# A change to a kernel

A Trainium2 kernel in raw Bass. Each change is traced through the code before it is run; then its result is given, and at the end why.

## The inputs

From the reference program:

~~~python
kernel_name = 'mk_seq_preln_d2_jaxref_r8_33eab3'
~~~

The reference program's inputs, by name, type and shape:

~~~text
L0_attn_X: float32 [4, 512, 256]
L0_attn_ln_g: float32 [256]
L0_attn_ln_b: float32 [256]
L0_attn_Wq: float32 [256, 256]
L0_attn_bq: float32 [256]
L0_attn_Wk: float32 [256, 256]
L0_attn_bk: float32 [256]
L0_attn_Wv: float32 [256, 256]
L0_attn_bv: float32 [256]
L0_attn_Wo: float32 [256, 256]
L0_attn_bo: float32 [256]
L0_ffn_gate_W_packed: int32 [2048, 128]
L0_ffn_gate_scales: float32 [2048, 8]
L0_ffn_up_W_packed: int32 [2048, 128]
L0_ffn_up_scales: float32 [2048, 8]
L0_ffn_down_W_packed: int32 [256, 1024]
L0_ffn_down_scales: float32 [256, 64]
L1_attn_Wq: float32 [256, 256]
L1_attn_bq: float32 [256]
L1_attn_Wk: float32 [256, 256]
L1_attn_bk: float32 [256]
L1_attn_Wv: float32 [256, 256]
L1_attn_bv: float32 [256]
L1_attn_Wo: float32 [256, 256]
L1_attn_bo: float32 [256]
L1_ffn_gate_w: float32 [64, 256]
L1_ffn_w_gate_up: float32 [64, 352, 256]
L1_ffn_w_down: float32 [64, 256, 176]
L1_ffn_ws_gate_up: float32 [704, 256]
L1_ffn_ws_down: float32 [256, 352]
~~~

## The kernel

This version passes the check below. Parts that the changes do not touch are left out, as marked.

~~~python
from contextlib import ExitStack
import numpy as np
import concourse.bass as bass
from concourse import mybir
F32 = mybir.dt.float32
F32R = mybir.dt.float32r
BF16 = mybir.dt.bfloat16
I32 = mybir.dt.int32
U32 = mybir.dt.uint32
ALU = mybir.AluOpType
ACT = mybir.ActivationFunctionType
AX_X = mybir.AxisListType.X
P = 128
D = 256
T = 2048
S = 512
B = T // S
CT = 4
CHUNK = CT * P
NCH = T // CHUNK
KD = D // P
NTT = T // P
LN_EPS = 1e-5
NEG = -1e30
class Scope:
    def __init__(self, nc, ctx, tag):
        self.nc, self.ctx, self.tag = nc, ctx, tag
    def sbuf(self, name, shape, dt=F32):
        return self.ctx.enter_context(self.nc.sbuf_tensor(f"{self.tag}_{name}", shape, dt))
    def psum(self, name, shape, dt=F32):
        return self.ctx.enter_context(self.nc.psum_tensor(f"{self.tag}_{name}", shape, dt))
    def sem(self, name):
        return self.ctx.enter_context(self.nc.semaphore(f"{self.tag}_{name}"))
def make_constants(nc, x_dram, x_sb, ident, ident_bf, mask_q):
    with ExitStack() as ctx:
        s = Scope(nc, ctx, "const")
        x_loaded, filled, shaped = s.sem("x_loaded"), s.sem("filled"), s.sem("shaped")
        block = ctx.enter_context(nc.Block())
        @block.sync
        def _(sp):
            for c in range(NCH):
                sp.dma_start(x_sb[:, c * CT:(c + 1) * CT, :],
                             x_dram[c].rearrange("(i p) d -> p i d", p=P)).then_inc(x_loaded, 16)
            sp.wait_ge(x_loaded, 16 * NCH)
        @block.gpsimd
        def _(pool):
            for t in (ident, ident_bf, mask_q):
                pool.memset(t[:, :], 0.0).then_inc(filled, 1)
            pool.wait_ge(filled, 3)
            for t in (ident, ident_bf):
                pool.affine_select(out=t[:, :], in_=t[:, :], compare_op=ALU.not_equal, fill=1.0, base=0,
                                   pattern=[[-1, P]], channel_multiplier=1).then_inc(shaped, 1)
            pool.affine_select(out=mask_q[:, :], in_=mask_q[:, :], compare_op=ALU.is_ge, fill=NEG, base=0,
                               pattern=[[-1, P]], channel_multiplier=1).then_inc(shaped, 1)
            pool.wait_ge(shaped, 3)
# ... lines 56 to 63 left out
class NormStats:
    def __init__(self, s, n=CT, tag=""):
        self.n = n
        self.stats = s.sbuf(f"stats{tag}", [P, n, 6])
        self.mv = s.sbuf(f"mv{tag}", [P, n, 2])
        self.var = s.sbuf(f"var{tag}", [P, n])
        self.inv = s.sbuf(f"inv{tag}", [P, n])
        self.root = s.sbuf(f"root{tag}", [P, n])
        self.tmp = s.sbuf(f"tmp{tag}", [P, n])
        self.rstd = s.sbuf(f"rstd{tag}", [P, n])
        self.inv_done = s.sem(f"inv_done{tag}")
        self.root_done = s.sem(f"root_done{tag}")
    def mean(self, i):
        return self.mv[:, i, 0:1]
    def on_vector(self, dve, tile, turn=0):
# ... lines 79 to 96 left out
    def on_scalar(self, act, turn=0):
# ... lines 98 to 101 left out
def project_qkv(nc, tag, x_sb, ident, w, affine, q_dram, k_dram, v_dram, heads, pitch):
    hd = D // heads
    with ExitStack() as ctx:
# ... lines 105 to 136 left out
        block = ctx.enter_context(nc.Block())
        NQ = 2 * KD
        @block.sync
        def _(sp):
# ... lines 141 to 162 left out
        def _(pool):
            pool.memset(vs[:, :, :], 0.0).then_inc(v_columns_set, 1)
            pool.wait_ge(v_columns_set, 1)
            for i in range(CT):
                pool.memset(v4[:, i, :, hd:hd + 1], 1.0).then_inc(v_columns_set, 1)
        @block.vector
        def _(dve):
# ... lines 170 to 191 left out
            def body(c, more):
# ... lines 193 to 195 left out
                for n in range(NQ):
                    j, m = n // KD, n % KD
                    dve.wait_ge(hi_done, c * NQ + n + 1)
                    dve.scalar_tensor_tensor(out=lo[:, j, m, :], in0=ps_qk[:, n, :], scalar=bqk[:, j, m:m + 1],
                                             in1=hi[:, j, m, :], op0=ALU.add, op1=ALU.subtract).then_inc(lo_done, 1)
                wait(dve, v_stored, c * 16)
                for b in range(2):
                    dve.wait_ge(v_done, c * 2 + b + 1)
                    dve.tensor_tensor(v4[:, 2 * b:2 * b + 2, :, 0:hd],
                                      ps_v[:, b, :, :].rearrange("p i (h c) -> p i h c", c=hd),
                                      bv[:, :].rearrange("p (h c) -> p h c", c=hd).unsqueeze(1)
                                      .to_broadcast([P, 2, heads, hd]), ALU.add).then_inc(v_written, 1)
# ... lines 208 to 213 left out
        def _(act):
# ... lines 215 to 238 left out
        def _(pe):
            def turn(c):
# ... lines 241 to 273 left out
class Unit:
    def __init__(self, t, c):
        self.t, self.c = t, c
        self.n = t * SLOTS + c
        self.slot = c % SLOTS
        self.turn = t + c // SLOTS
    def plus(self, d):
        return Unit(self.t, self.c + d)
    def exists(self):
        return not isinstance(self.n, int) or 0 <= self.n < UNITS
def attention(nc, tag, ident, ident_bf, mask_q, q_dram, k_dram, v_dram, att_dram,
# ... lines 285 to 289 left out
    rows = hu * pitch
    last_part = len(parts) - 1
    n_loads = sum(len(q) + len(k) for q, k in parts)
    with ExitStack() as ctx:
# ... lines 294 to 327 left out
        block = ctx.enter_context(nc.Block())
        def loop(eng, body):
            for u in range(-1, SLOTS):
                body(Unit(0, u))
            with eng.Fori(1, UNITS // SLOTS - 1) as t:
                for c in range(SLOTS):
                    body(Unit(t, c))
            for u in range(UNITS - SLOTS, UNITS + 2):
                body(Unit(0, u))
# ... lines 337 to 350 left out
        def _(sp):
# ... lines 352 to 365 left out
            def load_maxima(u):
# ... lines 367 to 369 left out
                for r in range(2):
                    sp.dma_start(qs[last_part][u.slot][NEG_ROW + r:NEG_ROW + r + 1, :, :].bitcast(F32),
                                 neg_t[r * nt:(r + 1) * nt, :]).then_inc(neg_loaded[u.slot], 16)
# ... lines 373 to 394 left out
        def set_rows(eng, stacks, is_k, z):
            stack, zeroed = stacks[last_part][z], zero_rows_set[z]
            ins = eng.memset(stack[64:P, :, :].bitcast(F32), 0.0)
            if is_k:
                ins.then_inc(zeroed, 1)
                eng.wait_ge(zeroed, 1)
# ... lines 401 to 405 left out
        def _(pool):
            set_rows(pool, qs, 0, 0)
            for z in range(1, SLOTS):
                set_rows(pool, qs, 0, z)
                set_rows(pool, ks, 1, z)
            def mask(u):
                if not u.exists():
                    return
                for n in range(nx):
                    pool.wait_ge(exp_done, u.n * nx + n + 1)
                    pool.sem_inc(exp_seen, 1)
                    diagonal = pt[:, 2 * n:2 * n + 2, 0:P]
                    pool.affine_select(out=diagonal, in_=diagonal, compare_op=ALU.is_ge, fill=0.0, base=0,
                                       pattern=[[0, 2], [1, P]], channel_multiplier=-1).then_inc(masked, 1)
            if causal:
                loop(pool, lambda u: mask(u.plus(-1)))
        @block.tensor
        def _(pe):
            def scores_q(u, step, part):
# ... lines 425 to 431 left out
                if step == 0 and part == 0:
                    pe.wait_ge(qk_loaded[z], (u.turn + 1) * 16 * n_loads)
                of_step = len(groups[step])
                for n in range((part * of_step + 1) // 2, ((part + 1) * of_step + 1) // 2):
                    g = group(step, n)
                    wait(pe, max_done, u.n * ng + g - 1)
                    bank = (u.c * ng + g) % 2
# ... lines 439 to 449 left out
            def scores_k(u, j, part):
# ... lines 451 to 453 left out
                if j == 0 and part == 0:
                    pe.wait_ge(neg_loaded[z], (u.turn + 1) * 32)
# ... lines 456 to 464 left out
            def values(u, j):
# ... lines 466 to 468 left out
                if j == 0:
                    pe.wait_ge(v_loaded[z], (u.turn + 1) * 16)
# ... lines 471 to 488 left out
            def turn_maxima(u):
# ... lines 490 to 493 left out
                pe.transpose(ps_tr[0:2 * nt, 0:P], neg[:, :, :].bitcast(F32).rearrange("p r n -> p (r n)"),
                             ident[:, :]).then_inc(neg_turned, 1)
# ... lines 496 to 516 left out
        def _(act):
# ... lines 518 to 532 left out
            def copy_maxima(u):
# ... lines 534 to 537 left out
                if w.exists():
                    act.wait_ge(neg_loaded[w.slot], (w.turn + 1) * 32)
# ... lines 540 to 551 left out
        def _(dve):
# ... lines 553 to 561 left out
            def split_maxima(u):
                if not u.exists():
                    return
                dve.drain()
                wait(dve, neg_turned, u.n)
                dve.tensor_scalar(neg[:, 0, :], mx[:, :, :].rearrange("p h i -> p (h i)"), -1.0, None, ALU.mult)
                dve.drain()
# ... lines 569 to 571 left out
                dve.drain()
            def normalize(u):
# ... lines 574 to 579 left out
                dve.drain()
                dve.tensor_tensor(att[:, :, :].rearrange("p i (h c) -> p i h c", c=hd), out[:, :, :, 0:hd],
                                  rsum[:, :, :, :].to_broadcast([P, CT, hu, hd]), ALU.mult).then_inc(normalized, 1)
# ... lines 583 to 592 left out
def project_out(nc, tag, x_sb, ident, wo, bo, att_dram, decoder=None, n_decoded=0, xn_all=None):
    with ExitStack() as ctx:
# ... lines 595 to 598 left out
        at = [s.sbuf(f"at{z}", [P, CT, D]) for z in range(2)]
        att_t = [s.sbuf(f"att_t{z}", [P, KD, CHUNK]) for z in range(2)]
        ps_t = s.psum("ps_t", [P, 2, KD, CHUNK])
        ps_y = s.psum("ps_y", [P, CT, S])
        weights_loaded = s.sem("weights_loaded")
        loaded = [s.sem(f"loaded{z}") for z in range(2)]
# ... lines 605 to 608 left out
        added = s.sem("added")
        block = ctx.enter_context(nc.Block())
        @block.sync
        def _(sp):
            def load(c):
                sp.dma_start(at[c % 2][:, :, :], att_dram[c * CHUNK:(c + 1) * CHUNK, :]
                             .rearrange("(i p) f -> p i f", p=P)).then_inc(loaded[c % 2], 16)
            load(0)
            sp.dma_start(b[:, :], bo.partition_broadcast(P)).then_inc(weights_loaded, 16)
            sp.dma_start(w[:, :, :], wo.rearrange("(k p) n -> p k n", p=P)).then_inc(weights_loaded, 16)
            load(1)
            for n in range(max(NCH - 2, n_decoded)):
                if n < n_decoded:
                    decoder.load(sp, n)
                if n < NCH - 2:
                    sp.wait_ge(turned, n + 1)
                    load(n + 2)
        @block.gpsimd
        def _(pool):
            pool.wait_ge(weights_loaded, 32)
            for i in range(NTT):
                pool.tensor_tensor(x_sb[:, i, :], x_sb[:, i, :], b[:, :], ALU.add).then_inc(biased, 1)
            for n in range(n_decoded):
                decoder.multiply(pool, n)
        @block.tensor
        def _(pe):
            def turn(c):
                pe.wait_ge(loaded[c % 2], 16 * (c // 2) + 16)
# ... lines 637 to 644 left out
            for c in range(NCH):
# ... lines 646 to 648 left out
                for i in range(CT):
                    wait(pe, added, (c - 1) * CT + i + 1)
# ... lines 651 to 655 left out
        def _(act):
            def copy(c):
                act.wait_ge(turned, c + 1)
                wait(act, made, (c - 1) * CT)
                act.activation(att_t[c % 2][:, :, :], ps_t[:, c % 2, :, :], ACT.Copy).then_inc(copied, 1)
            copy(0)
            for n in range(max(NCH, n_decoded)):
                if n + 1 < NCH:
                    copy(n + 1)
                if n < n_decoded:
                    decoder.halve(act, n)
                    decoder.convert(act, n)
                if ns and n < NCH:
                    ns.on_scalar(act, n)
        @block.vector
        def _(dve):
            if decoder:
                decoder.set_table(dve)
            for c in range(NCH):
                if c < n_decoded:
                    decoder.look_up(dve, c)
                for i in range(CT):
                    dve.wait_ge(biased, c * CT + i + 1)
                    dve.wait_ge(made, c * CT + i + 1)
                    dve.tensor_tensor(x_sb[:, c * CT + i, :], x_sb[:, c * CT + i, :], ps_y[:, i, 0:D], ALU.add)\
                        .then_inc(added, 1)
                if ns:
                    dve.drain()
                    ns.on_vector(dve, lambda i: x_sb[:, c * CT + i, :], c)
                    for i in range(CT):
                        t = c * CT + i
                        dve.tensor_scalar(xn_all[:, t, :], x_sb[:, t, :], ns.mean(i), ns.rstd[:, i:i + 1],
                                          ALU.subtract, ALU.mult)
            for n in range(NCH, n_decoded):
                decoder.look_up(dve, n)
def mlp(nc, tag, x_sb, ident, w_gate, w_up, w_down, sizes, func, xn_all=None, on_sync=None, on_gpsimd=None,
        on_vector=None, decoder=None, n_decoded=0, first=None, split=False):
    nm = len(sizes)
    starts = [sum(sizes[:m]) for m in range(nm)]
    with ExitStack() as ctx:
# ... lines 696 to 705 left out
        ps_y = s.psum("ps_y", [P, 2, S])
# ... lines 707 to 715 left out
        added = s.sem("added")
        block = ctx.enter_context(nc.Block())
# ... lines 718 to 731 left out
        def _(dve):
# ... lines 733 to 735 left out
            def norm(c):
                wait(dve, turned, c)
                for i in range(CT):
# ... lines 739 to 743 left out
                    dve.tensor_scalar(xn[:, i:i + 1, :], x_sb[:, tile, :], ns.mean(i), ns.rstd[:, i:i + 1],
                                      ALU.subtract, ALU.mult).then_inc(normed, 1)
# ... lines 746 to 750 left out
            def body(c, more):
# ... lines 752 to 770 left out
                for i in range(CT):
                    dve.wait_ge(made, c * CT + i + 1)
                    tile = x_sb[:, bass.ds(c * CT + i, 1), :]
                    dve.tensor_tensor(tile, tile, ps_y[:, i % 2, 0:D].unsqueeze(1), ALU.add).then_inc(added, 1)
# ... lines 775 to 781 left out
        def _(act):
# ... lines 783 to 806 left out
        def _(pe):
            def turn(c):
# ... lines 809 to 814 left out
            def body(c, more):
# ... lines 816 to 831 left out
                for i in range(CT):
                    wait(pe, added, c * CT + i - 1)
# ... lines 834 to 842 left out
class Decoder:
    def __init__(self, s, codes, scales, out, order):
        self.codes, self.scales, self.out, self.order = codes, scales, out, order
        self.n = len(order)
        self.code = [s.sbuf(f"code{z}", [P, PIECE], I32) for z in range(2)]
        self.scale = [s.sbuf(f"scale{z}", [P, PIECE]) for z in range(2)]
        self.half = [s.sbuf(f"half{z}", [P, PIECE]) for z in range(2)]
        self.table = s.sbuf("table", [P, 1], I32)
        self.shift = s.sbuf("shift", [P, 2, PIECE], I32)
        self.product = s.sbuf("product", [P, 2, PIECE])
        self.mag = s.sbuf("mag", [P, 2, PIECE], I32)
        self.magf = s.sbuf("magf", [P, 2, PIECE])
        self.sign = s.sbuf("sign", [P, 2, PIECE], I32)
        self.signed = [s.sbuf(f"signed{z}", [P, 2, PIECE], I32) for z in range(2)]
        self.loaded = [s.sem(f"loaded{z}") for z in range(2)]
        self.halved = s.sem("halved")
        self.read = s.sem("read")
        self.converted = s.sem("converted")
        self.multiplied = s.sem("multiplied")
        self.high_done = s.sem("high_done")
        self.low_done = s.sem("low_done")
# ... lines 864 to 870 left out
    def load(self, sp, n):
        z, (w, cols) = n % 2, self.place(n)
        wait(sp, self.read, n - 1)
        sp.dma_start(self.code[z][:, :], self.codes[w][:, cols]).then_inc(self.loaded[z], 16)
        sp.dma_start(self.scale[z][:, :], self.scales[w][:, cols].unsqueeze(1).to_broadcast([8, 16, PIECE]))\
            .then_inc(self.loaded[z], 16)
    def set_table(self, dve):
        dve.memset(self.table[:, :], TABLE)
        dve.drain()
    def look_up(self, dve, n):
# ... lines 881 to 883 left out
        dve.wait_ge(self.loaded[z], 32 * (n // 2 + 1))
# ... lines 885 to 888 left out
        dve.drain()
# ... lines 890 to 895 left out
        dve.drain()
        wait(dve, self.converted, n)
        dve.tensor_scalar(self.mag[:, :, :], self.shift[:, :, :], 15, None, ALU.bitwise_and).then_inc(self.read, 1)
    def halve(self, act, n):
        z = n % 2
        act.wait_ge(self.loaded[z], 32 * (n // 2 + 1))
# ... lines 902 to 911 left out
    def multiply(self, pool, n):
        z, (w, cols) = n % 2, self.place(n)
        if n and self.is_pair(n - 1):
            w1, cols1 = self.place(n - 1)
            done = self.pairs_before(n)
            pool.wait_ge(self.high_done, done)
            pool.tensor_tensor(self.out[w1][1][:, :, cols1], self.product[:, :, :],
                               self.out[w1][0][:, :, cols1].bitcast(F32), ALU.subtract).then_inc(self.low_done, 1)
# ... lines 920 to 922 left out
        pool.tensor_tensor(out, self.magf[:, :, :], self.signed[z][:, :, :].bitcast(F32),
                           ALU.mult).then_inc(self.multiplied, 1)
NE = 64
TOP = 6
FE = 176
FEP = FE // 2
FPAD = 96
# ... lines 930 to 939 stand in the diff
        row = s.sbuf("row", [P, NTT, 1])
        row2 = s.sbuf("row2", [P, NTT, 1])
        shifted = s.sbuf("shifted", [P, NTT, NE])
        exps = s.sbuf("exps", [P, NTT, NE])
        scores = s.sbuf("scores", [P, NTT, NE])
        idx = s.sbuf("idx", [P, NTT, 8], U32)
        idxf = s.sbuf("idxf", [P, NTT, 8], BF16)
        mask = [s.sbuf(f"mask{z}", [P, NTT, NE], BF16) for z in range(2)]
        mask_bf = s.sbuf("mask_bf", [P, NTT, NE], BF16)
        before = s.sbuf("before", [P, P], BF16)
# ... lines 950 to 952 left out
        tiles = s.sbuf("tiles", [P, NE])
# ... lines 954 to 958 left out
        owner = s.sbuf("owner", [P, 2, 1])
        owner_i = s.sbuf("owner_i", [P, 2], I32)
# ... lines 961 to 966 left out
        filled = s.sem("filled")
        shaped = s.sem("shaped")
# ... lines 969 to 978 left out
        block = ctx.enter_context(nc.Block())
        @block.sync
        def _(sp):
            sp.dma_start(gw[:, :, :], gate_w.rearrange("(p k) n -> p k n", k=KD)).then_inc(gw_loaded, 16)
            n = load_shared(sp, shared_loaded)
            sp.wait_ge(owned, 1)
            sp.dma_start(expert_dram.rearrange("(p j) -> p j", p=P), owner_i[:, :]).then_inc(owner_stored, 16)
            sp.wait_ge(owner_stored, 16)
            sp.wait_ge(shared_loaded, n)
        @block.gpsimd
        def _(pool):
            pool.memset(ones[:, :], 1.0).then_inc(filled, 1)
            pool.wait_ge(filled, 1)
            pool.affine_select(out=before[:, :], in_=ones[:, :], compare_op=ALU.is_gt, fill=0.0, base=0,
                               pattern=[[1, P]], channel_multiplier=-1).then_inc(shaped, 1)
            pool.iota(iota_e[:, :], pattern=[[1, NE]], base=0, channel_multiplier=0,
# ... lines 995 to 1000 stand in the diff
                act.wait_ge(turned, i + 1)
                if i >= 2:
                    act.wait_ge(logits_done, i - 1)
                act.activation(xt[:, i % 2, :, :], ps_t[:, i % 2, 0:KD * P].rearrange("p (k t) -> p k t", k=KD),
                               ACT.Copy).then_inc(xt_ready, 1)
            act.wait_ge(shifted_done, 1)
            act.activation(exps[:, :, :], shifted[:, :, :], ACT.Exp).then_inc(exps_done, 1)
        @block.tensor
        def _(pe):
            pe.wait_ge(gw_loaded, 16)
            def turn(i):
# ... lines 1012 to 1017 left out
            for i in range(NTT):
                if i + 1 < NTT:
                    turn(i + 1)
                pe.wait_ge(xt_ready, i + 1)
                if i >= 2:
                    pe.wait_ge(logits_copied, i - 1)
                for k in range(KD):
# ... lines 1025 to 1031 stand in the diff
                for j in range(i):
                    pe.matmul(out, ones[:, :], mask_bf[:, j, :], start=j == 0, stop=False)
                pe.matmul(out, before[:, :], mask_bf[:, i, :], start=i == 0, stop=True)
            for j in range(NTT):
                ins = pe.matmul(ps_n[:, 0:NE], ones[:, :], mask_bf[:, j, :], start=j == 0, stop=j == NTT - 1)
            ins.then_inc(placed, 1)
        @block.vector
        def _(dve):
# ... lines 1040 to 1042 left out
            dve.drain()
            full = [P, NTT, NE]
            dve.tensor_reduce(row[:, :, :], logits[:, :, :], AX_X, ALU.max)
            dve.drain()
# ... lines 1047 to 1050 left out
            dve.drain()
            dve.reciprocal(row2[:, :, :], row[:, :, :])
            dve.drain()
            dve.tensor_tensor(scores[:, :, :], exps[:, :, :], row2[:, :, :].to_broadcast(full), ALU.mult)
            dve.drain()
            for i in range(NTT):
                dve.max(top[:, i, :], scores[:, i, :])
            dve.drain()
            for i in range(NTT):
                dve.max_index(idx[:, i, :], top[:, i, :], scores[:, i, :])
            dve.tensor_reduce(row[:, :, :], top[:, :, 0:TOP], AX_X, ALU.add)
            dve.drain()
            dve.tensor_copy(idxf[:, :, :], idx[:, :, :])
# ... lines 1064 to 1075 stand in the diff
                out = mask[(k + 1) % 2] if k < TOP - 1 else mask_bf
                ins = dve.tensor_tensor(out[:, :, :], mask[k % 2][:, :, :], chosen[:, k, :, :], ALU.add)
            ins.then_inc(mask_done, 1)
            dve.wait_ge(placed, 1)
            dve.tensor_scalar(count[:, :], ps_n[:, 0:NE], float(P - 1), None, ALU.add)
            dve.drain()
            dve.tensor_scalar(tiles_i[:, :], count[:, :], P.bit_length() - 1, None, ALU.logical_shift_right)
            dve.drain()
            dve.tensor_copy(tiles[:, :], tiles_i[:, :])
            dve.drain()
            dve.tensor_copy(incl[0][:, :], tiles[:, :])
            z, d = 0, 1
            while d < NE:
                dve.drain()
# ... lines 1090 to 1092 left out
            dve.drain()
# ... lines 1094 to 1097 left out
            dve.drain()
            dve.tensor_scalar(start[:, :], incl[1 - z][:, :], float(P), None, ALU.mult)
            dve.tensor_reduce(owner[:, :, :], passed[:, :, :], AX_X, ALU.add)
            dve.drain()
            dve.tensor_scalar(owner_i[:, :], owner[:, :, 0], float(NE - 1), None, ALU.min).then_inc(owned, 1)
            half = NTT // 2
            for b in range(2):
# ... lines 1105 to 1112 stand in the diff
        self.scattered = s.sem("scattered")
    def pick(self, dve, c):
        tiles = bass.ds(c * CT, CT)
        dve.tensor_tensor(self.picked[:, :, :, :], self.chosen[:, :, tiles, :],
                          self.slot[:, tiles, :].unsqueeze(1).to_broadcast([P, TOP, CT, NE]), ALU.mult)
        dve.drain()
        dve.tensor_reduce(self.slot_f[:, :, :, :], self.picked[:, :, :, :], AX_X, ALU.add)
        dve.drain()
        dve.tensor_copy(self.slots[:, :, tiles], self.slot_f[:, :, :, 0]).then_inc(self.slots_ready, 1)
    def send(self, pool):
        for i in range(NTT):
            if i % CT == 0:
                pool.wait_ge(self.slots_ready, i // CT + 1)
# ... lines 1126 to 1156 stand in the diff
        gs = s.sbuf("gs", [P, FE])
        hid = s.sbuf("hid", [P, 2 * FPAD])
        ht = [s.sbuf(f"ht{z}", [FPAD, 2, P]) for z in range(2)]
        y = [s.sbuf(f"y{z}", [P, D]) for z in range(R)]
        ps_x = s.psum("ps_x", [P, S])
        ps_gu = s.psum("ps_gu", [P, G, S])
        ps_h = s.psum("ps_h", [P, S])
        ps_y = s.psum("ps_y", [P, G, S])
        pads_set = s.sem("pads_set")
        cells_loaded = [s.sem(f"cells_loaded{z}") for z in range(R // G)]
        x_loaded = [s.sem(f"x_loaded{z}") for z in range(R)]
# ... lines 1168 to 1171 left out
        gu_done = s.sem("gu_done")
        acted = s.sem("acted")
        gated = s.sem("gated")
        h_turned = s.sem("h_turned")
# ... lines 1176 to 1182 stand in the diff
                self.t, self.c = t, c
                self.n = t * R + c
                self.slot, self.bank = c % R, c % G
                self.turn = t + c // R
            def plus(self, d):
                return Tile(self.t, self.c + d)
            def exists(self):
                return not isinstance(self.n, int) or 0 <= self.n < NTILE
        TURNS = NTILE // R
        def loop(eng, body):
            for u in range(-2, R):
                body(Tile(0, u))
            with eng.Fori(1, TURNS - 2) as t:
                for c in range(R):
                    body(Tile(t, c))
            for u in range((TURNS - 2) * R, NTILE + 1):
                body(Tile(0, u))
        @block.sync
        def _(sp):
            def load(u, first):
# ... lines 1203 to 1209 left out
                sp.wait_ge(pads_set, z + 1) if first else sp.wait_ge(y_done, last)
                if z % G == G - 1 and next_group.exists():
                    sp.wait_ge(cells_loaded[next_group.slot // G], 16 * (next_group.turn + 1))
                sp.dma_start(wd[z][0:FEP, :, :], w2[bass.ds(e, 1)].rearrange("o (p k) d -> p (o k) d", k=2))\
                    .then_inc(wd_loaded[z], 16)
            def load_cells(u):
                sp.dma_start(cells[u.slot // G][:, :], expert_dram[bass.ds(u.n, G)].unsqueeze(0))\
                    .then_inc(cells_loaded[u.slot // G], 16)
            def step(u, first, more=True):
# ... lines 1219 to 1224 stand in the diff
            for u in range(R):
                step(Tile(0, u), True)
            with sp.Fori(1, TURNS - 1) as t:
                for c in range(R):
                    step(Tile(t, c), False)
            for u in range((TURNS - 1) * R, NTILE):
                step(Tile(0, u), False, u + R - G + 1 < NTILE)
        @block.tensor
        def _(pe):
            def turn_x(u):
                if not u.exists():
                    return
# ... lines 1237 to 1243 stand in the diff
                    return
                pe.wait_ge(wgu_loaded[u.slot], 16 * (u.turn + 1))
                pe.wait_ge(xt_ready, u.n + 1)
                if u.plus(-G).exists():
# ... lines 1248 to 1260 left out
            def down(u):
                if not u.exists():
                    return
                pe.wait_ge(wd_loaded[u.slot], 16 * (u.turn + 1))
                pe.wait_ge(ht_ready, u.n + 1)
                if u.plus(-G).exists():
                    pe.wait_ge(y_copied, u.n - G + 1)
# ... lines 1268 to 1270 left out
                ins.then_inc(y_done, 1)
# ... lines 1272 to 1279 left out
        def _(act):
            def copy_x(u):
# ... lines 1282 to 1286 left out
                act.activation(xt[:, u.bank, :, :], ps_x[:, 0:KD * P].rearrange("p (k t) -> p k t", k=KD), ACT.Copy)\
                    .then_inc(xt_ready, 1)
            def gate(u):
                if not u.exists():
                    return
# ... lines 1292 to 1317 stand in the diff
                if not u.exists():
                    return
                dve.wait_ge(acted, u.n + 1)
                wait(dve, h_turned, u.n)
                dve.tensor_tensor(hid[:, 0:FE], gs[:, :], ps_gu[:, u.bank, FE:2 * FE], ALU.mult).then_inc(gated, 1)
            def copy_h(u):
# ... lines 1324 to 1326 left out
                if u.plus(-2).exists():
                    dve.wait_ge(y_done, u.n - 1)
                dve.tensor_copy(ht[u.c % 2][:, :, :], ps_h[0:FPAD, 0:2 * P].rearrange("p (k t) -> p k t", k=2))\
                    .then_inc(ht_ready, 1)
# ... lines 1331 to 1341 stand in the diff
            for z in range(R):
# ... lines 1343 to 1413 stand in the diff
                        for n in ("gate", "up"))
# ... lines 1415 to 1429 stand in the diff
            [P] * (MLP // P), ACT.Gelu_apprx_tanh, on_sync=on_sync, on_gpsimd=on_gpsimd,
            decoder=decoder, n_decoded=beside_projection, first=lambda m: 2 * (m * P // PIECE + 1), split=True)
def program(nc, a, y):
    with ExitStack() as ctx:
        s = Scope(nc, ctx, "all")
        x_sb = s.sbuf("x", [P, NTT, D])
        ident = s.sbuf("ident", [P, P])
        ident_bf = s.sbuf("ident_bf", [P, P], BF16)
        mask_q = s.sbuf("mask_q", [P, P], BF16)
        q_dram = nc.dram_tensor("q_parts", [2, D, T], F32, kind="Internal").ap()
# ... lines 1440 to 1446 stand in the diff
            affine = (a["L0_attn_ln_g"], a["L0_attn_ln_b"]) if layer == 0 else None
            v_dram = nc.dram_tensor(f"v{layer}", [T, heads * pitch], F32, kind="Internal").ap()
            scale = (D // heads) ** -0.5 if layer == 0 else SCALE_1
            project_qkv(nc, f"qkv{layer}", x_sb, ident, w, affine, q_dram, k_dram, v_dram, heads, pitch)
# ... lines 1451 to 1463 stand in the diff
def kernel(**inputs):
    import concourse.bacc as bacc
    from concourse.bass_utils import run_bass_kernel_spmd
    inp = {n: np.asarray(v) for n, v in inputs.items()}
# ... lines 1468 to 1476 left out
    gs, us, ds = (inp[f"L0_ffn_{n}_scales"] for n in ("gate", "up", "down"))
# ... lines 1478 to 1495 left out
~~~

## The check

Each version is built for the chip and then run in the instruction-level simulator with its race detector on. The run must end, and the outputs must be finite and agree with the reference within bounds. A version can fail by a data race, a semaphore race, a deadlock, NaN or inf, wrong values, a read of memory that it has not written, or a refusal by the build. The simulator fills memory that was never written with NaN and refuses most reads of bytes that still belong to an earlier tile.

## Change 1, to the kernel above

~~~diff
--- before.py
+++ after.py
@@ -930,10 +930,18 @@
 NTILE = (T * TOP - NE) // P + NE
 NSLOT = NTILE * P
 TOP_EPS = 1e-20
-def route(nc, tag, ident, gate_w, xn_all, weights, chosen, slot, expert_dram, load_shared):
+ROW_W = D
+ROW_ID = D + TOP
+ROW_AT = D + 2 * TOP
+ROW = D + 16
+SUMS = 3
+SUM_ROWS = T + P
+def route(nc, tag, ident, gate_w, rows, chosen, slot, expert_dram, load_shared):
+    xn_all = rows[:, :, 0:D]
     with ExitStack() as ctx:
         s = Scope(nc, ctx, tag)
         gw = s.sbuf("gw", [P, KD, NE])
+        token = s.sbuf("token", [P, NTT], I32)
         xt = s.sbuf("xt", [P, 2, KD, P])
         logits = s.sbuf("logits", [P, NTT, NE])
         top = s.sbuf("top", [P, NTT, 8])
@@ -995,6 +1003,8 @@
                       allow_small_or_imprecise_dtypes=True).then_inc(shaped, 1)
             pool.iota(iota_t[:, :], pattern=[[1, 2]], base=0, channel_multiplier=2,
                       allow_small_or_imprecise_dtypes=True).then_inc(shaped, 1)
+            pool.iota(token[:, :], pattern=[[P, NTT]], base=0, channel_multiplier=1).then_inc(shaped, 1)
+            pool.memset(rows[:, :, ROW_AT + 1:ROW], 0.0).then_inc(shaped, 1)
         @block.scalar
         def _(act):
             for i in range(NTT):
@@ -1025,7 +1035,7 @@
                     ins = pe.matmul(ps_l[:, i % 2, 0:NE], xt[:, i % 2, k, :], gw[:, k, :],
                                     start=k == 0, stop=k == KD - 1)
                 ins.then_inc(logits_done, 1)
-            pe.wait_ge(shaped, 3)
+            pe.wait_ge(shaped, 4)
             pe.wait_ge(mask_done, 1)
             for i in range(NTT):
                 out = ps_pos[:, i // (NTT // 2), i % (NTT // 2), :]
@@ -1064,12 +1074,15 @@
             dve.tensor_scalar(row2[:, :, :], row[:, :, :], TOP_EPS, None, ALU.add)
             dve.drain()
             dve.reciprocal(row[:, :, :], row2[:, :, :])
-            dve.wait_ge(shaped, 3)
+            dve.wait_ge(shaped, 5)
             for k in range(TOP):
                 dve.tensor_tensor(chosen[:, k, :, :], iota_e[:, :].unsqueeze(1).to_broadcast(full),
                                   idxf[:, :, k:k + 1].to_broadcast(full), ALU.is_equal)
             dve.drain()
-            dve.tensor_tensor(weights[:, :, :], top[:, :, 0:TOP], row[:, :, :].to_broadcast([P, NTT, TOP]), ALU.mult)
+            dve.tensor_tensor(rows[:, :, ROW_W:ROW_W + TOP], top[:, :, 0:TOP],
+                              row[:, :, :].to_broadcast([P, NTT, TOP]), ALU.mult)
+            dve.tensor_copy(rows[:, :, ROW_ID:ROW_ID + TOP], idx[:, :, 0:TOP])
+            dve.tensor_copy(rows[:, :, ROW_AT:ROW_AT + 1].bitcast(I32), token[:, :].unsqueeze(2))
             dve.tensor_tensor(mask[0][:, :, :], chosen[:, 0, :, :], chosen[:, 1, :, :], ALU.add)
             for k in range(2, TOP):
                 dve.drain()
@@ -1105,8 +1118,8 @@
                 dve.tensor_tensor(slot[:, b * half:(b + 1) * half, :], ps_pos[:, b, :, :],
                                   start[:, :].unsqueeze(1).to_broadcast([P, half, NE]), ALU.add)
 class Scatter:
-    def __init__(self, s, xn_all, chosen, slot, slots, sorted_dram):
-        self.xn_all, self.chosen, self.slot, self.slots, self.dram = xn_all, chosen, slot, slots, sorted_dram
+    def __init__(self, s, rows, chosen, slot, slots, sorted_dram):
+        self.rows, self.chosen, self.slot, self.slots, self.dram = rows, chosen, slot, slots, sorted_dram
         self.picked = s.sbuf("picked", [P, TOP, CT, NE])
         self.slot_f = s.sbuf("slot_f", [P, TOP, CT, 1])
         self.slots_ready = s.sem("slots_ready")
@@ -1126,31 +1139,51 @@
             for k in range(TOP):
                 pool.indirect_dma_start(out=self.dram[:, :],
                                         out_offset=bass.IndirectOffsetOnAxis(ap=self.slots[:, k, i:i + 1], axis=0),
-                                        in_=self.xn_all[:, i, :], in_offset=None).then_inc(self.scattered, 16)
+                                        in_=self.rows[:, i, :], in_offset=None).then_inc(self.scattered, 16)
         pool.wait_ge(self.scattered, 16 * TOP * NTT)
-ZERO = 1024
-class ZeroFill:
-    def __init__(self, s, dram):
-        self.zero = s.sbuf("zero", [P, ZERO])
-        self.zero_set, self.zeroed = s.sem("zero_set"), s.sem("zeroed")
-        self.flat = dram.rearrange("(p r) d -> p (r d)", p=P)
+FILL = 3
+class EmptySlots:
+    def __init__(self, s, sorted_dram, sums):
+        self.empty = s.sbuf("empty", [P, FILL, ROW])
+        self.spare = s.sbuf("spare", [P, 1], I32)
+        self.spare_set, self.zero_set, self.row_set = s.sem("spare_set"), s.sem("zero_set"), s.sem("row_set")
+        self.filled = s.sem("filled")
+        self.slots = sorted_dram.rearrange("(r p) d -> p r d", p=P)
+        self.sums = [a.rearrange("(r p) d -> p r d", p=P) for a in sums]
     def set(self, pool):
-        pool.memset(self.zero[:, :], 0.0).then_inc(self.zero_set, 1)
+        pool.memset(self.empty[:, :, :], 0.0).then_inc(self.zero_set, 1)
+        pool.iota(self.spare[:, :], pattern=[[0, 1]], base=T, channel_multiplier=1).then_inc(self.spare_set, 1)
     def store(self, sp):
+        n = 0
         sp.wait_ge(self.zero_set, 1)
-        size = self.flat.shape[1]
-        starts = range(0, size, ZERO)
-        for a in starts:
-            n = min(ZERO, size - a)
-            sp.dma_start(self.flat[:, a:a + n], self.zero[:, 0:n]).then_inc(self.zeroed, 16)
-        sp.wait_ge(self.zeroed, 16 * len(starts))
-def experts(nc, tag, ident, w1, w2, expert_dram, sorted_dram, out_dram):
+        for a in self.sums:
+            rows = a.shape[1]
+            for r in range(0, rows, FILL):
+                m = min(FILL, rows - r)
+                sp.dma_start(a[:, r:r + m, :], self.empty[:, 0:m, 0:D]).then_inc(self.filled, 16)
+                n += 1
+        sp.wait_ge(self.filled, 16 * n)
+        sp.wait_ge(self.spare_set, 1)
+        for r in range(FILL):
+            sp.dma_start(self.empty[:, r, ROW_AT:ROW_AT + 1].bitcast(I32), self.spare[:, :]).then_inc(self.row_set, 16)
+        sp.wait_ge(self.row_set, 16 * FILL)
+        for r in range(0, NTILE, FILL):
+            m = min(FILL, NTILE - r)
+            sp.dma_start(self.slots[:, r:r + m, :], self.empty[:, 0:m, :]).then_inc(self.filled, 16)
+            n += 1
+        sp.wait_ge(self.filled, 16 * n)
+def experts(nc, tag, ident, w1, w2, expert_dram, sorted_dram, sums):
     R = 6
     G = 3
     with ExitStack() as ctx:
         s = Scope(nc, ctx, tag)
         cells = [s.sbuf(f"cells{z}", [1, G], I32) for z in range(R // G)]
-        x = [s.sbuf(f"x{z}", [P, D]) for z in range(R)]
+        x = [s.sbuf(f"x{z}", [P, ROW]) for z in range(R)]
+        owner_i = s.sbuf("owner_i", [P, NTILE], I32)
+        owner = s.sbuf("owner", [P, NTILE])
+        picked = s.sbuf("picked", [P, TOP])
+        share = [s.sbuf(f"share{z}", [P, 1]) for z in range(R)]
+        at = [s.sbuf(f"at{z}", [P, 1], U32) for z in range(R)]
         wgu = [s.sbuf(f"wgu{z}", [P, KD, 2 * FE]) for z in range(R)]
         wd = [s.sbuf(f"wd{z}", [FPAD, 2, D]) for z in range(R)]
         xt = s.sbuf("xt", [P, G, KD, P])
@@ -1176,7 +1209,9 @@
         ht_ready = s.sem("ht_ready")
         y_done = s.sem("y_done")
         y_copied = s.sem("y_copied")
-        y_stored = [s.sem(f"y_stored{z}") for z in range(R)]
+        y_added = [s.sem(f"y_added{z}") for z in range(R)]
+        owner_loaded = s.sem("owner_loaded")
+        shared_out = s.sem("shared_out")
         block = ctx.enter_context(nc.Block())
         class Tile:
             def __init__(self, t, c):
@@ -1219,6 +1254,7 @@
                 load(u, first)
                 if u.slot % G == G - 1 and more:
                     load_cells(u.plus(R - G + 1))
+            sp.dma_start(owner_i[:, :], expert_dram[0:NTILE].partition_broadcast(P)).then_inc(owner_loaded, 16)
             for u in range(0, R, G):
                 load_cells(Tile(0, u))
             sp.wait_ge(cells_loaded[0], 16)
@@ -1237,7 +1273,7 @@
                 wait(pe, xt_ready, u.n)
                 pe.wait_ge(x_loaded[u.slot], 16 * (u.turn + 1))
                 for k in range(KD):
-                    ins = pe.transpose(ps_x[:, k * P:(k + 1) * P], x[u.slot][:, k::KD], ident[:, :])
+                    ins = pe.transpose(ps_x[:, k * P:(k + 1) * P], x[u.slot][:, k:D:KD], ident[:, :])
                 ins.then_inc(x_turned, 1)
             def gate_up(u):
                 if not u.exists():
@@ -1292,26 +1328,19 @@
                 act.wait_ge(gu_done, u.n + 1)
                 wait(act, gated, u.n)
                 act.activation(gs[:, :], ps_gu[:, u.bank, 0:FE], ACT.Silu).then_inc(acted, 1)
-            def store(u):
-                if not u.exists():
-                    return
-                act.wait_ge(y_copied, u.n + 1)
-                act.dma_start(out_dram[bass.ds(u.n * P, P), :], y[u.slot][:, :]).then_inc(y_stored[u.slot], 16)
             def load_x(u):
-                if u.exists():
-                    act.dma_start(x[u.slot][:, :], sorted_dram[bass.ds(u.n * P, P), :]).then_inc(x_loaded[u.slot], 16)
+                if not u.exists():
+                    return
+                if u.plus(-R).exists():
+                    act.wait_ge(shared_out, u.n - R + 1)
+                act.dma_start(x[u.slot][:, :], sorted_dram[bass.ds(u.n * P, P), :]).then_inc(x_loaded[u.slot], 16)
             for u in range(R):
                 load_x(Tile(0, u))
             def body(u):
                 copy_x(u.plus(2))
                 gate(u.plus(1))
-                if u.plus(2).exists():
-                    load_x(u.plus(2 + R))
-                store(u.plus(-2))
+                load_x(u.plus(2 + R))
             loop(act, body)
-            store(Tile(0, NTILE - 1))
-            for z in range(R):
-                act.wait_ge(y_stored[z], 16 * ((NTILE - 1 - z) // R + 1))
         @block.vector
         def _(dve):
             def mul(u):
@@ -1331,11 +1360,23 @@
             def copy_y(u):
                 if not u.exists():
                     return
+                dve.wait_ge(y_done, u.n + 1)
+                dve.tensor_scalar(y[u.slot][:, :], ps_y[:, u.bank, 0:D], share[u.slot][:, 0:1], None, ALU.mult)\
+                    .then_inc(y_copied, 1)
+            def take_share(u):
+                if not u.exists():
+                    return
                 if u.plus(-R).exists():
-                    dve.wait_ge(y_stored[u.slot], 16 * u.turn)
-                dve.wait_ge(y_done, u.n + 1)
-                dve.tensor_copy(y[u.slot][:, :], ps_y[:, u.bank, 0:D]).then_inc(y_copied, 1)
+                    dve.wait_ge(y_added[u.slot], 16 * u.turn)
+                dve.wait_ge(x_loaded[u.slot], 16 * (u.turn + 1))
+                dve.tensor_copy(at[u.slot][:, :], x[u.slot][:, ROW_AT:ROW_AT + 1].bitcast(U32))
+                dve.scalar_tensor_tensor(out=picked[:, :], in0=x[u.slot][:, ROW_ID:ROW_ID + TOP],
+                                         scalar=owner[:, bass.ds(u.n, 1)], in1=x[u.slot][:, ROW_W:ROW_W + TOP],
+                                         op0=ALU.is_equal, op1=ALU.mult, accum_out=share[u.slot][:, :])\
+                    .then_inc(shared_out, 1)
+                dve.drain()
             def body(u):
+                take_share(u.plus(2))
                 copy_h(u)
                 mul(u.plus(1))
                 copy_y(u.plus(-1))
@@ -1343,71 +1384,83 @@
                 dve.memset(wd[z][64:FPAD, :, :], 0.0).then_inc(pads_set, 1)
             dve.memset(hid[:, FE:2 * FPAD], 0.0).then_inc(pads_set, 1)
             dve.wait_ge(pads_set, R + 1)
+            dve.wait_ge(owner_loaded, 16)
+            dve.tensor_copy(owner[:, :], owner_i[:, :])
+            dve.drain()
             loop(dve, body)
-def gather_add(nc, tag, x_sb, weights, slots, out_dram, y_dram):
-    R = 6
+        @block.gpsimd
+        def _(pool):
+            def add(u):
+                if not u.exists():
+                    return
+                before = u.plus(-SUMS)
+                if before.exists():
+                    pool.wait_ge(y_added[before.slot], 16 * (before.turn + 1))
+                pool.wait_ge(y_copied, u.n + 1)
+                pool.indirect_dma_start(out=sums[u.c % SUMS][:, :],
+                                        out_offset=bass.IndirectOffsetOnAxis(ap=at[u.slot][:, 0:1], axis=0),
+                                        in_=y[u.slot][:, :], in_offset=None, compute_op=ALU.add)\
+                    .then_inc(y_added[u.slot], 16)
+            for n in range(NTILE):
+                add(Tile(0, n))
+            for z in range(R):
+                pool.wait_ge(y_added[z], 16 * ((NTILE - 1 - z) // R + 1))
+def add_sums(nc, tag, x_sb, sums, y_dram):
     with ExitStack() as ctx:
         s = Scope(nc, ctx, tag)
-        got = [s.sbuf(f"got{z}", [P, D]) for z in range(R)]
-        gathered = [s.sem(f"gathered{z}") for z in range(R)]
+        got = [[s.sbuf(f"got{c}_{k}", [P, CT, D]) for k in range(SUMS)] for c in range(NCH)]
+        loaded = [[s.sem(f"loaded{c}_{k}") for k in range(SUMS)] for c in range(NCH)]
         added = s.sem("added")
         stored = s.sem("stored")
         block = ctx.enter_context(nc.Block())
-        @block.gpsimd
-        def _(pool):
-            for i in range(NTT):
-                for k in range(TOP):
-                    n = i * TOP + k
-                    if n >= R:
-                        pool.wait_ge(added, n - R + 1)
-                    pool.indirect_dma_start(out=got[n % R][:, :], out_offset=None, in_=out_dram[:, :],
-                                            in_offset=bass.IndirectOffsetOnAxis(ap=slots[:, k, i:i + 1], axis=0))\
-                        .then_inc(gathered[n % R], 16)
+        @block.scalar
+        def _(act):
+            for c in range(NCH):
+                for k in range(SUMS):
+                    act.dma_start(got[c][k][:, :, :], sums[k][c * CHUNK:(c + 1) * CHUNK, :]
+                                  .rearrange("(i p) d -> p i d", p=P)).then_inc(loaded[c][k], 16)
         @block.vector
         def _(dve):
-            for i in range(NTT):
-                for k in range(TOP):
-                    n = i * TOP + k
-                    dve.wait_ge(gathered[n % R], 16 * (n // R + 1))
-                    if n:
-                        dve.wait_ge(added, n)
-                    dve.scalar_tensor_tensor(out=x_sb[:, i, :], in0=got[n % R][:, :], scalar=weights[:, i, k:k + 1],
-                                             in1=x_sb[:, i, :], op0=ALU.mult, op1=ALU.add).then_inc(added, 1)
+            for c in range(NCH):
+                for k in range(SUMS):
+                    dve.wait_ge(loaded[c][k], 16)
+                    if k:
+                        dve.wait_ge(added, c * SUMS + k)
+                    tiles = x_sb[:, c * CT:(c + 1) * CT, :]
+                    dve.tensor_tensor(tiles, tiles, got[c][k][:, :, :], ALU.add).then_inc(added, 1)
         @block.sync
         def _(sp):
             for c in range(NCH):
-                sp.wait_ge(added, (c + 1) * CT * TOP)
+                sp.wait_ge(added, (c + 1) * SUMS)
                 sp.dma_start(y_dram[c].rearrange("(i p) d -> p i d", p=P), x_sb[:, c * CT:(c + 1) * CT, :])\
                     .then_inc(stored, 16)
             sp.wait_ge(stored, 16 * NCH)
-def moe(nc, ctx, x_sb, xn_all, ident, gate_w, w1, w2, ws_gate_up, ws_down, sorted_dram, y_dram):
+def moe(nc, ctx, x_sb, rows, ident, gate_w, w1, w2, ws_gate_up, ws_down, sorted_dram, sums, y_dram):
     FS = ws_down.shape[0]
     sizes = [P, P, FS - 2 * P]
     s = Scope(nc, ctx, "moe")
-    weights = s.sbuf("weights", [P, NTT, TOP])
     slots = s.sbuf("slots", [P, TOP, NTT], U32)
     sgu = s.sbuf("sgu", [P, KD, 2 * FS])
     sd = s.sbuf("sd", [P, len(sizes), D])
     chosen = s.sbuf("chosen", [P, TOP, NTT, NE], BF16)
     slot = s.sbuf("slot", [P, NTT, NE])
-    scatter = Scatter(s, xn_all, chosen, slot, slots, sorted_dram)
+    scatter = Scatter(s, rows, chosen, slot, slots, sorted_dram)
     expert_dram = nc.dram_tensor("tile_expert", [2 * P], I32, kind="Internal").ap()
-    out_dram = nc.dram_tensor("y_sorted", [NSLOT, D], F32, kind="Internal").ap()
     def load_shared(sp, loaded):
         sp.dma_start(sgu[:, :, :], ws_gate_up.rearrange("(p k) f -> p k f", k=KD)).then_inc(loaded, 16)
         for m, r in enumerate(sizes):
             sp.dma_start(sd[0:r, m, :], ws_down[m * P:m * P + r, :]).then_inc(loaded, 16)
         return 16 * (1 + len(sizes))
-    route(nc, "route", ident, gate_w, xn_all, weights, chosen, slot, expert_dram, load_shared)
+    route(nc, "route", ident, gate_w, rows, chosen, slot, expert_dram, load_shared)
     mlp(nc, "shared", x_sb, ident, sgu[:, :, 0:FS], sgu[:, :, FS:2 * FS], lambda m: sd[0:sizes[m], m, :],
         sizes, ACT.Silu,
-        xn_all=xn_all, on_gpsimd=scatter.send, on_vector=scatter.pick)
-    experts(nc, "experts", ident, w1, w2, expert_dram, sorted_dram, out_dram)
-    gather_add(nc, "combine", x_sb, weights, slots, out_dram, y_dram)
+        xn_all=rows[:, :, 0:D], on_gpsimd=scatter.send, on_vector=scatter.pick)
+    experts(nc, "experts", ident, w1, w2, expert_dram, sorted_dram, sums)
+    add_sums(nc, "combine", x_sb, sums, y_dram)
 MLP = 2048
 BLOCK = 32
 SCALE_1 = 0.5
-def decoded_mlp(nc, x_sb, ident, wo, bo, att_dram, codes, scales, sorted_dram):
+def decoded_mlp(nc, x_sb, ident, wo, bo, att_dram, codes, scales, sorted_dram, sums):
     with ExitStack() as ctx:
         s = Scope(nc, ctx, "mlp_w")
         w_gate, w_up = (tuple(s.sbuf(n + part, [P, KD, MLP], F32R) for part in ("_high", "_low"))
@@ -1415,15 +1468,15 @@
         w_down = s.sbuf("down", [P, KD, MLP])
         order = [(w, n) for n in range(MLP // PIECE) for w in (0, 1)] + [(2, n) for n in range(MLP // PIECE)]
         decoder = Decoder(s, codes, scales, [w_gate, w_up, w_down], order)
-        zeros = ZeroFill(s, sorted_dram)
+        slots = EmptySlots(s, sorted_dram, sums)
         beside_projection = 4
         project_out(nc, "out0", x_sb, ident, wo, bo, att_dram, decoder, beside_projection)
         def on_sync(sp):
             for n in range(beside_projection, decoder.n):
                 decoder.load(sp, n)
-            zeros.store(sp)
+            slots.store(sp)
         def on_gpsimd(pool):
-            zeros.set(pool)
+            slots.set(pool)
             for n in range(beside_projection, decoder.n):
                 decoder.multiply(pool, n)
         mlp(nc, "mlp", x_sb, ident, w_gate, w_up, lambda m: w_down[:, m % 2, m // 2 * D:(m // 2 + 1) * D],
@@ -1440,7 +1493,8 @@
         k_dram = nc.dram_tensor("k_parts", [2, D, T], F32, kind="Internal").ap()
         att_dram = nc.dram_tensor("att", [T, D], F32, kind="Internal").ap()
         first_sem = nc.free_semaphores[0]
-        sorted_dram = nc.dram_tensor("x_sorted", [NSLOT, D], F32, kind="Internal").ap()
+        sorted_dram = nc.dram_tensor("x_sorted", [NSLOT, ROW], F32, kind="Internal").ap()
+        sums = [nc.dram_tensor(f"y_sum{k}", [SUM_ROWS, D], F32, kind="Internal").ap() for k in range(SUMS)]
         make_constants(nc, a["L0_attn_X"], x_sb, ident, ident_bf, mask_q)
         for layer, heads, pitch, causal, parts in ((0, 16, 32, True, PARTS_16), (1, 4, 66, False, PARTS_64)):
             w = {n: a[f"L{layer}_attn_{n}"] for n in ("Wq", "bq", "Wk", "bk", "Wv", "bv", "Wo", "bo")}
@@ -1451,13 +1505,14 @@
             attention(nc, f"att{layer}", ident, ident_bf, mask_q, q_dram, k_dram, v_dram, att_dram,
                       heads, pitch, causal, parts, scale)
             if layer == 1:
-                xn_all = s.sbuf("xn_all", [P, NTT, D])
-                project_out(nc, "out1", x_sb, ident, w["Wo"], w["bo"], att_dram, xn_all=xn_all)
+                rows = s.sbuf("rows", [P, NTT, ROW])
+                project_out(nc, "out1", x_sb, ident, w["Wo"], w["bo"], att_dram, xn_all=rows[:, :, 0:D])
             else:
-                decoded_mlp(nc, x_sb, ident, w["Wo"], w["bo"], att_dram, a["codes"], a["scales"], sorted_dram)
+                decoded_mlp(nc, x_sb, ident, w["Wo"], w["bo"], att_dram, a["codes"], a["scales"], sorted_dram,
+                            sums)
                 nc.all_engine_barrier(sems_to_clear=range(first_sem, nc.free_semaphores[0]))
-        moe(nc, ctx, x_sb, xn_all, ident, a["L1_ffn_gate_w"], a["L1_ffn_w_gate_up"], a["L1_ffn_w_down"],
-            a["L1_ffn_ws_gate_up"], a["L1_ffn_ws_down"], sorted_dram, y)
+        moe(nc, ctx, x_sb, rows, ident, a["L1_ffn_gate_w"], a["L1_ffn_w_gate_up"], a["L1_ffn_w_down"],
+            a["L1_ffn_ws_gate_up"], a["L1_ffn_ws_down"], sorted_dram, sums, y)
 def by_parity(m):
     r = m.shape[0]
     return m.reshape(r, MLP // D, P, 2).transpose(0, 1, 3, 2).reshape(r, MLP)
~~~

### Trace

1. Hunks in order.
   - Constants ROW_W=256, ROW_ID=262, ROW_AT=268, ROW=272, SUMS=3, SUM_ROWS=2176. `route` takes `rows` and gains `token`.
   - Pool gains an iota and a memset, both on `shaped`. PE waits 4, DVE waits 5.
   - DVE writes weights, ids and token numbers into `rows`.
   - `Scatter` sends 272-wide rows.
   - `EmptySlots` replaces `ZeroFill`: three sums and `sorted_dram` are filled, with semaphores spare_set, zero_set, row_set, filled.
   - `experts`: wider `x`, plus owner_i, owner, picked, share, at. y_stored becomes y_added; owner_loaded and shared_out are new. ACT stores are removed, DVE gains `take_share`, Pool gains accumulating scatters.
   - `add_sums` replaces `gather_add`. Callers pass `rows` and `sums`.

2. `shaped` in `route`. The Pool order is affine_select (1), iota_e (2), iota_t (3), token (4), memset (5). PE needs `before`, made by increment 1, so 4 covers it. DVE reads `token`, made by increment 4, and `dve.wait_ge(shaped, 5)` covers it.

3. Who writes every column of `rows`? Columns 0:256 come from `project_out` through `xn_all=rows[:, :, 0:D]`; 256:262 are weights, 262:268 ids, 268 the token and 269:272 the memset. That is 272 of 272. The PE transposes in `route` take columns 0:256, disjoint from the memset and the DVE writes. `row` is written by the reciprocal and read after the `dve.drain()` behind the `chosen` loop.

4. Are the token numbers right? The iota gives token[p,i] = 128i+p. `x_dram[c].rearrange("(i p) d -> p i d")` places token 512c+128i+p at tile 4c+i, which is the same number. The copy is int32 to int32 with values at most 2047, below the 2^24 that the Trainium skill's VectorE page gives as exact. The integer's bits lie in an fp32 row, but only DMA and `.bitcast(U32)` touch them. The id copy converts uint32 to fp32, exact up to 63.

5. `EmptySlots.store` by hand.
   - Each sum has 2176/128 = 17 row groups: r=0,3,...,15, the last m=2, so 6 DMAs. Three sums give n=18, and the wait is 288.
   - Only then do 3 DMAs put `spare` into column 268 of `empty`, after `spare_set` 1. The wait 48 ends them.
   - NTILE = 12224//128+64 = 159, so 53 DMAs follow. The last has m=3, n=71, and the wait is 1136.
   - All waits are on full totals, so shared counting does no harm. The first reader follows `zero_set`.
   - Slot 128r+p gets index 2048+p, at most 2175, inside 2176 rows.
   - `empty` takes 3264 bytes where `zero` took 4096.

6. Can the scatter of real rows collide with this fill? The fill finishes inside the layer 0 mlp block, with SP waiting. The scatter runs in layer 1 behind `all_engine_barrier`. The row shapes [P,272] and [NSLOT,272] agree.

7. ACT loads of `x`. The first six, tiles 0..5, have no predecessor and no wait. body(-2) does copy_x(0), then load_x(6), which waits shared_out >= 1. body(5) loads 13; t=1,c=0 (n=6) loads 14. The last loop trip, t=23,c=5 (n=143), loads 151; the tail goes from u=144 (152) to u=150 (158). The slot is (c+8)%6, the slot of tile u+2. `copy_x` lines are partly left out; its visible place before load_x is kept. The DVE reads of that slot end with shared_out. The `at` copy stands before the incrementing instruction on the same engine, whose queue the skill calls strict FIFO, so the increment comes behind it.

8. `take_share` on DVE. It waits x_loaded[slot] >= 16(turn+1). For tile 7, slot 1, turn 1, y_added[1] >= 16 means tile 1 is added, which frees `at`, `share` and `y` of slot 1. `owner` is copied after owner_loaded 16 and drained. The source expert_dram[0:159] lies in the 256 entries that `route` stored and waited for. The drain after each call orders `picked`, and orders `share` before copy_y three bodies later.

9. Is the arithmetic of the share right? (id == owner)*weight over six columns leaves the one matching weight, provided `accum_out` adds. The Trainium skill says of ScalarE that its accumulator adds, but does not say which operation this VectorE form applies; a product would give zero. The code plainly relies on a sum, and this stays the main open point. An empty slot has weights 0, so its share is 0 and y is a finite zero. Operands: two SBUF inputs and an SBUF scalar, all starting at partition 0, so the quadrant hazard of the VectorE page does not arise.

10. Can the new waits close a cycle? DVE body(u) needs x of u+2, issued in ACT body(u-6). That load needs take_share(u-4), which is first in DVE body(u-6). It also needs y_added of u-4; copy_y(u-4) ran in DVE body(u-3), and Pool then needs only y_added of u-7. Every edge points to an earlier body. At the start, SP issues the owner_i DMA before any wait on cells, so DVE reaches its loop.

11. Pool adds. The skill warns that accumulating DMAs lose updates when two overlap on the same bytes, and when one DMA repeats an index. Tile n uses sums[n%3] and waits the full completion of n-3: n=3 waits y_added[0] >= 16, n=9 waits y_added[0] >= 32 (tile 6), and n=158 waits tile 155, slot 5, turn 25, >= 416. Tiles n, n-1 and n-2 go to different tensors. Within one tile all rows belong to one expert, a token picks an expert once, and fillers are 2048+p, so indices are unique. Accumulation is issued from GpSimd, as required. `at` is written before the `take_share` drain and so before y_copied.

12. The removed ACT stores took their final waits along. The new final waits on Pool: z=0..2 give 27 completions, z=3..5 give 26, together 159. copy_y(158) happens at u=159, inside the tail. The PSUM release through y_copied keeps its count, now from tensor_scalar with one PSUM input.

13. The transpose uses `k:D:KD`: 128 columns for k=0 and 1, none from the added 16.

14. `add_sums`. Twelve [P,4,256] buffers take 48 KiB after the expert buffers are freed. Each has its own semaphore. k=1 in chunk 2 waits added >= 7, made by k=0 of that chunk. k=0 touches a fresh chunk. SP waits 3, 6, 9, 12. Sum rows 0..2047 are all zero-filled and then accumulated.

15. Among the remaining growth, `rows` adds 1 KiB and semaphores rise by a few. The full total cannot be formed.

16. Weighing: no ordering fault emerged. The riskiest new access is the accumulating scatter into the sums, closed by `pool.wait_ge(y_added[before.slot], 16 * (before.turn + 1))`. What is left over is the accumulator's operation and the dynamic scalar `owner[:, bass.ds(u.n, 1)]`. The forecast is that the version passes.

Verdict before the run: it passes the check (chance of passing: 82 in 100).

### Result

The version passed the check. It also gave the right result on a Trainium2 chip.

## Why change 1 passed

A near version read memory that it had not written, or went out of bounds:

~~~text
RuntimeError: Attempt to read data for sbuf tensor all_rows (id: 139) accessed memory that's potentially conflicting with
  - att1_qs0_0 (line 29, 
~~~

From that version to this one:

~~~diff
--- before.py
+++ after.py
@@ -1005,4 +1005,5 @@
                       allow_small_or_imprecise_dtypes=True).then_inc(shaped, 1)
             pool.iota(token[:, :], pattern=[[P, NTT]], base=0, channel_multiplier=1).then_inc(shaped, 1)
+            pool.memset(rows[:, :, ROW_AT + 1:ROW], 0.0).then_inc(shaped, 1)
         @block.scalar
         def _(act):
@@ -1074,5 +1075,5 @@
             dve.drain()
             dve.reciprocal(row[:, :, :], row2[:, :, :])
-            dve.wait_ge(shaped, 4)
+            dve.wait_ge(shaped, 5)
             for k in range(TOP):
                 dve.tensor_tensor(chosen[:, k, :, :], iota_e[:, :].unsqueeze(1).to_broadcast(full),
@@ -1401,5 +1402,6 @@
                                         in_=y[u.slot][:, :], in_offset=None, compute_op=ALU.add)\
                     .then_inc(y_added[u.slot], 16)
-            loop(pool, lambda u: add(u.plus(-1)))
+            for n in range(NTILE):
+                add(Tile(0, n))
             for z in range(R):
                 pool.wait_ge(y_added[z], 16 * ((NTILE - 1 - z) // R + 1))
~~~

The easiest place to break was the widened payload. `in_=self.rows[:, i, :]` sends all 272 columns of every row, but the DVE writes and `project_out` fill only 0:269: 256 features, 6 weights, 6 ids and 1 token number. Columns 269, 270 and 271 have no other writer. `pool.memset(rows[:, :, ROW_AT + 1:ROW], 0.0)` fills them. `dve.wait_ge(shaped, 5)` makes DVE wait for it, and the later `slots_ready` wait on Pool carries that order to the scatter.

The near version lacks the memset and waits for 4. Its message is a read of `all_rows` that meets bytes of `att1_qs0_0`, an attention buffer that used the space before. The message does not name the reading instruction; likely it is the scatter, the printed read that covers the padding. The rule comes from the message and the stated check: the simulator refuses most reads of bytes that still belong to an earlier tile.

In the printed code no computation uses those three columns after the scatter (`load_x` only copies them into `x`), so harm on a chip from the near version is unlikely (not run). The Pool loop also differs between the versions, but it touches no byte of `rows`.

The trace in hindsight. The forecast was right. Step 3 decided it: it counted 272 of 272 columns and named the memset as writer of 269:272. Step 16 ranked another access, the accumulating scatter, as riskiest, while the near version failed on the padding.

Step 10 is false in "Every edge points to an earlier body": by its own account the load in ACT body(u-6) needs take_share(u-4) in DVE body(u-6), the same body number. No cycle follows, since that take_share does not depend on that load.

Step 9 left the operation of `accum_out` open; the right result in the simulator and on the chip fits a sum here and rules out a product. Step 7 rested partly on left-out `copy_x` lines, and step 15 on a total that could not be formed; the build settles the space.

To carry over. When a DMA payload row is widened and rounded up, count the writers of every column, padding included, and check that the padding's write is ordered before the first DMA that sends the whole row.
